# A change to a kernel

A Trainium2 kernel in Tile for eight cores. Each change is traced through the code before it is run; then its result is given, and at the end why.

## The inputs

From the reference program:

~~~python
kernel_name = 'mk_flamingo_gated_d1_seqx_r4_5e74d6'
~~~

The reference program's inputs, by name, type and shape, before any split over the cores:

~~~text
x: bfloat16 [4, 512, 512]
ctx_2048: bfloat16 [4, 512, 512]
g_xattn: bfloat16 [1]
g_ffn: bfloat16 [1]
L0_xattn_w: bfloat16 [512]
L0_xattn_u: bfloat16 [512]
L0_ffn_ln1_w: bfloat16 [512]
L0_ffn_ln2_w: bfloat16 [512]
L0_ffn_Wq: bfloat16 [512, 512]
L0_ffn_Wk: bfloat16 [512, 512]
L0_ffn_Wv: bfloat16 [512, 512]
L0_ffn_Wo: bfloat16 [512, 512]
L0_ffn_A: bfloat16 [512, 16]
L0_ffn_B: bfloat16 [16, 2048]
L0_ffn_W_in_base: bfloat16 [2048, 512]
L0_ffn_W_up_base: bfloat16 [2048, 512]
L0_ffn_W_down: bfloat16 [512, 2048]
~~~

## The kernel

This version passes the check below.

~~~python
import math
from contextlib import ExitStack
import concourse.bass as bass
import concourse.tile as tile
from concourse import mybir
from concourse.libnrt import (
    PhysicalAddress,
    get_dma_mask_from_physical,
    logical_to_physical_core_id,
)
from concourse.masks import make_identity
BF = mybir.dt.bfloat16
F32 = mybir.dt.float32
ACTF = mybir.ActivationFunctionType
ALU = mybir.AluOpType
AX = mybir.AxisListType
POOL = mybir.EngineType.Pool
PAIR_AXES = ("core_a", "core_b")
NEG = -1e38
LN_EPS = 1e-5
RMS_EPS = 1e-6
SLICE_AXES = ("hbm", "core_a", "core_b")
def input_shard_spec():
    return {
        "x": (PAIR_AXES, None, None),
        "ctx_2048": (PAIR_AXES, None, "hbm"),
        "L0_xattn_w": ("hbm",),
        "L0_xattn_u": ("hbm",),
        "L0_ffn_ln1_w": (PAIR_AXES,),
        "L0_ffn_Wq": ("hbm", PAIR_AXES),
        "L0_ffn_Wk": ("hbm", PAIR_AXES),
        "L0_ffn_Wv": ("hbm", PAIR_AXES),
        "L0_ffn_Wo": (None, "hbm"),
        "L0_ffn_B": (None, SLICE_AXES),
        "L0_ffn_W_in_base": (SLICE_AXES, None),
        "L0_ffn_W_up_base": (SLICE_AXES, None),
        "L0_ffn_W_down": (None, SLICE_AXES),
    }
def _phys(arm, rank):
    base = arm.logical - arm.logical % 8
    return logical_to_physical_core_id(base + rank, arm.node_id_4, trn_type="TRN2")
def _send(tc, cc, local, plan, after=None, last=()):
    for arm in tc.SwitchCoreId([POOL]):
        me = arm.logical % 8
        src_phys = _phys(arm, me)
        taken = 0
        transfers = []
        todo = []
        for dst_rank, dst, src, sem, count in plan(me):
            dst_phys = _phys(arm, dst_rank)
            todo.append((get_dma_mask_from_physical(src_phys, dst_phys), dst_phys, dst, src, sem, count))
        narrow = 0xFFFF
        for t in todo:
            narrow &= t[0]
        for allowed, dst_phys, dst, src, sem, count in sorted(todo, key=lambda t: bin(t[0]).count("1")):
            free = [e for e in range(16) if (allowed & ~taken) >> e & 1]
            pick = sorted(free, key=lambda e: (narrow >> e & 1, e))[:count]
            assert len(pick) == count
            mask = sum(1 << e for e in pick)
            taken |= mask
            pa = PhysicalAddress.from_phys(dst_phys)
            transfers.append(
                bass.RemoteDMATransfer(
                    dma_engine_mask=mask,
                    srcs=[src],
                    dsts=[bass.Dst(dst, rid=pa.rid, pnc=pa.pnc, write_sem=sem.sem)],
                    alu_op=bass.HOSTGEN_ALU_COPY,
                )
            )
        if transfers:
            cc.remote_dma_fused(transfers, local_sem=local)
            n = bin(taken).count("1")
            cc.wait_inc(local, n, acquire_for_writing=[p[2] for p in plan(me)],
                        block_collective=me in last)
        if after is not None:
            after(me)
def kernel(tc, ins, outs):
    nc = tc.nc
    out = outs[0]
    V, S, G, T = nc.vector, nc.scalar, nc.gpsimd, nc.tensor
    with ExitStack() as es:
        big = es.enter_context(tc.sbuf_pool(name="big", bufs=1))
        wk = es.enter_context(tc.sbuf_pool(name="wk", bufs=2))
        ps = es.enter_context(tc.psum_pool(name="ps", bufs=2))
        es.enter_context(tc.manual_schedule())
        def bt(shape, dt, name):
            return big.tile(shape, dt, name=name, tag=name)
        def pS(shape, dt, name):
            return ps.tile(shape, dt, name=name, tag="S", bufs=1)
        def pT0(shape, dt, name):
            return ps.tile(shape, dt, name=name, tag="T0", bufs=1)
        def pT1(shape, dt, name):
            return ps.tile(shape, dt, name=name, tag="T1", bufs=1)
        pTT = (pT0, pT1)
        def pF(shape, dt, name):
            return ps.tile(shape, dt, name=name, tag="F", bufs=2)
        px = pF
        S.preload_act_table_set("natural_log_exp_and_others")
        x_sb = bt([128, 4, 512], BF, "x_sb")
        xo_sb = bt([128, 4, 256], BF, "xo_sb")
        c_sb = bt([128, 4, 256], BF, "c_sb")
        vec = bt([9, 128], BF, "vec")
        gx = bt([128, 2], BF, "gx")
        wo_n = bt([128, 4, 256], BF, "wo_n")
        a_n = bt([128, 4, 16], BF, "a_n")
        wq_n = bt([128, 2, 128], BF, "wq_n")
        wk_n = bt([128, 2, 128], BF, "wk_n")
        wv_n = bt([128, 2, 128], BF, "wv_n")
        win_n = bt([128, 2, 512], BF, "win_n")
        wup_n = bt([128, 2, 512], BF, "wup_n")
        wd_n = bt([128, 4, 256], BF, "wd_n")
        xr = ins["x"][0].rearrange("(t p) c -> p t c", p=128)
        for t in range(4):
            nc.sync.dma_start(out=x_sb[:, t], in_=xr[:, t])
        nc.sync.dma_start(out=c_sb[:], in_=ins["ctx_2048"][0].rearrange("(t p) c -> p t c", p=128))
        nc.sync.dma_start(out=wq_n[:], in_=ins["L0_ffn_Wq"].rearrange("(t p) f -> p t f", p=128))
        nc.sync.dma_start(out=wk_n[:], in_=ins["L0_ffn_Wk"].rearrange("(t p) f -> p t f", p=128))
        nc.sync.dma_start(out=a_n[:], in_=ins["L0_ffn_A"].rearrange("(t p) f -> p t f", p=128))
        nc.sync.dma_start(out=wo_n[:], in_=ins["L0_ffn_Wo"].rearrange("(t p) f -> p t f", p=128))
        pid = nc.sync.partition_id()
        half = nc.sync.snap(pid % 2)
        hoff = nc.sync.snap(half * 256)
        poff = nc.sync.snap((1 - half) * 256)
        nc.sync.dma_start(out=xo_sb[:], in_=xr[:, :, bass.ds(hoff, 256)])
        nc.sync.dma_start(out=wv_n[:], in_=ins["L0_ffn_Wv"].rearrange("(t p) f -> p t f", p=128))
        nc.sync.dma_start(out=wup_n[:], in_=ins["L0_ffn_W_up_base"].rearrange("(t p) f -> p t f", p=128))
        nc.sync.dma_start(out=win_n[:], in_=ins["L0_ffn_W_in_base"].rearrange("(t p) f -> p t f", p=128))
        nc.sync.dma_start(out=wd_n[:], in_=ins["L0_ffn_W_down"].rearrange("(t p) f -> p t f", p=128))
        dpid = nc.vector.partition_id()
        dhalf = nc.vector.snap(dpid % 2)
        apid = nc.scalar.partition_id()
        x_off = [nc.vector.snap(dhalf * 256), nc.scalar.snap((apid % 2) * 256 + 128)]
        offs_half = [nc.vector.snap((1 - dhalf) * 256), nc.vector.snap(dhalf * 256)]
        ident = bt([128, 128], BF, "ident")
        G.memset(ident[:], 0.0)
        G.affine_select(out=ident[:], in_=ident[:], pattern=[[-1, 128]], compare_op=ALU.not_equal,
                        fill=1.0, base=0, channel_multiplier=1)
        nc.gpsimd.dma_start(out=vec[0:2], in_=ins["L0_xattn_w"].rearrange("(t p) -> t p", p=128))
        nc.gpsimd.dma_start(out=vec[2:4], in_=ins["L0_xattn_u"].rearrange("(t p) -> t p", p=128))
        nc.gpsimd.dma_start(out=vec[4:5], in_=ins["L0_ffn_ln1_w"].rearrange("(t p) -> t p", p=128))
        nc.gpsimd.dma_start(out=vec[5:9], in_=ins["L0_ffn_ln2_w"].rearrange("(t p) -> t p", p=128))
        nc.gpsimd.dma_start(out=gx[:, 0:1], in_=ins["g_xattn"][:].unsqueeze(0).to_broadcast([128, 1]))
        nc.gpsimd.dma_start(out=gx[:, 1:2], in_=ins["g_ffn"][:].unsqueeze(0).to_broadcast([128, 1]))
        epsb = bt([128, 1], F32, "epsb")
        V.memset(epsb[:], LN_EPS)
        ones = bt([128, 128], BF, "ones")
        V.memset(ones[:], 1.0 / 512.0)
        o_t = [bt([128, 516], F32, f"o{i}") for i in range(2)]
        pq_t = [bt([128, 2, 514], BF, f"pq{i}") for i in range(2)]
        for i in range(2):
            V.memset(o_t[i][:, 0:1], NEG)
            V.memset(pq_t[i][:, :, 0:1], 0.0)
        hm = bt([128, 4], F32, "hm")
        G.memset(hm[:], 1.0)
        G.affine_select(out=hm[:], in_=hm[:], pattern=[[-32, 4]], compare_op=ALU.is_ge,
                        fill=0.0, base=0, channel_multiplier=1)
        G.affine_select(out=hm[:], in_=hm[:], pattern=[[32, 4]], compare_op=ALU.is_ge,
                        fill=0.0, base=31, channel_multiplier=-1)
        wB = bt([128, 4, 2304], BF, "wB")
        wC = bt([128, 4, 2, 512], BF, "wC")
        wA = bt([128, 4, 656], BF, "wA")
        wAo = bt([128, 640], BF, "wAo")
        x1r = [bt([128, 2, 512], BF, f"x1r{i}") for i in range(2)]
        at_r = bt([128, 2, 64], F32, "at_r")
        pr = [bt([128, 256], BF, f"pr{i}") for i in range(4)]
        fin = [[bt([128, 4, 256], BF, f"fin{i}_{h}") for h in range(2)] for i in range(4)]
        mm = [bt([128, 4, 128], BF, f"mm{g}") for g in range(2)]
        sel = bt([128, 128], BF, "sel")
        vaug = bt([128, 4, 8, 17], BF, "vaug")
        mod = bt([128, 4, 4, 32], BF, "mod")
        mq = bt([128, 128], BF, "mq")
        mk = bt([128, 128], BF, "mk")
        def consts1():
            G.memset(mq[:], 0.0)
            G.affine_select(out=mq[:], in_=mq[:], pattern=[[-1, 128]], compare_op=ALU.is_ge,
                            fill=-1e30, base=0, channel_multiplier=1)
            G.memset(mk[:], 0.0)
            G.affine_select(out=mk[:], in_=mk[:], pattern=[[1, 128]], compare_op=ALU.is_ge,
                            fill=-1e30, base=0, channel_multiplier=-1)
            G.memset(sel[:], 0.0)
            for j in range(4):
                G.memset(sel[32 * j:32 * j + 1], 1.0)
            G.memset(vaug[:, :, :, 16:17], 1.0)
            for g in range(2):
                G.memset(mm[g][:].bitcast(F32), 0.0)
            G.memset(mod[:].bitcast(F32), 0.0)
        G.memset(wB[:, 0, 2048:2304].bitcast(F32), 0.0)
        consts1()
        cc = es.enter_context(
            tc.collective(
                replica_groups=[list(range(8))],
                shared_outs=[wA[:], wB[:], wC[:], x1r[0][:], x1r[1][:], at_r[:]] + [t[:] for t in pr + fin[0] + fin[1] + fin[2] + fin[3]],
                sems=21,
            )
        )
        sem_a, sem_b, sem_b2, sem_c, sem_x0, sem_x1, sem_at, sem_l, sem_a2 = cc.sems[:9]
        p_sems, f_sems = cc.sems[9:13], (cc.sems[13:17], cc.sems[17:21])
        for i in range(4):
            nc.sync.dma_start(out=wB[32 * i:32 * i + 16, 0, 2048:2304], in_=ins["L0_ffn_B"][:, :])
        def tr_to(src, name, alloc, cts=(0, 1), p=None):
            if p is None:
                p = alloc([128, 2, 512], BF, name)
            for ct in cts:
                for t in range(4):
                    T.transpose(p[:, ct, t * 128:(t + 1) * 128], src[:, t, ct * 128:(ct + 1) * 128], ident[:])
            return p
        vT = bt([128, 2, 512], BF, "vT")
        xT = bt([128, 2, 512], BF, "xT")
        st = bt([128, 4, 6], F32, "st")
        mv = bt([128, 4, 2], F32, "mv")
        for t in range(4):
            V.bn_stats(st[:, t], x_sb[:, t])
            if t:
                V.bn_aggr(mv[:, t - 1], st[:, t - 1])
        V.bn_aggr(mv[:, 3], st[:, 3])
        r1 = bt([128, 4], F32, "r1")
        S.activation(r1[:], mv[:, :, 1], ACTF.Ln, bias=epsb[:])
        S.activation(r1[:], r1[:], ACTF.Exp, scale=-0.5)
        def prep_qk():
            p = px([128, 512], BF, "pw1")
            for t in range(2):
                T.transpose(p[:, t * 128:(t + 1) * 128], wq_n[:, t], ident[:])
                T.transpose(p[:, 256 + t * 128:256 + (t + 1) * 128], wk_n[:, t], ident[:])
            S.activation(wAo[:, 0:512], p[:], ACTF.Copy, scale=l1s[:])
        vps = px([128, 16], BF, "vps")
        T.transpose(vps[:, 0:9], vec[:], ident[0:9, 0:9])
        vt = bt([128, 9], F32, "vt")
        V.tensor_copy(vt[:], vps[:, 0:9])
        cpos = bt([128, 2], F32, "cpos")
        cneg = bt([128, 2], F32, "cneg")
        l1s = bt([128, 1], F32, "l1s")
        V.scalar_tensor_tensor(cneg[:], vt[:, 0:2], -1.0, vt[:, 2:4], ALU.mult, ALU.subtract)
        V.tensor_tensor(cpos[:], vt[:, 0:2], vt[:, 2:4], ALU.add)
        V.tensor_scalar(l1s[:], vt[:, 4:5], 32.0 ** -0.25, None, ALU.mult)
        pc = tr_to(c_sb, "pc", px)
        ktok = bt([128, 4, 256], BF, "ktok")
        nmr = bt([128, 4], F32, "nmr")
        V.scalar_tensor_tensor(nmr[:], mv[:, :, 0], -1.0, r1[:], ALU.mult, ALU.mult)
        kT = [pS([128, 512], BF, "pk"), pT1([128, 512], BF, "pk")]
        for ct in range(2):
            for t in range(4):
                cs = slice(128 * ct, 128 * ct + 128)
                if ct == 0:
                    V.tensor_scalar(ktok[:, t, cs], x_sb[:, t, bass.ds(x_off[0], 128)], mv[:, t, 0:1], r1[:, t:t + 1],
                                    ALU.subtract, ALU.mult)
                else:
                    S.activation(ktok[:, t, cs], x_sb[:, t, bass.ds(x_off[1], 128)], ACTF.Identity,
                                 bias=nmr[:, t:t + 1], scale=r1[:, t:t + 1])
                T.transpose(kT[ct][:, t * 128:(t + 1) * 128], ktok[:, t, cs], ident[:])
        S.activation(vT[:], pc[:], ACTF.Copy)
        prep_qk()
        tg = bt([128, 2], F32, "tg")
        V.tensor_scalar(tg[:], gx[:], 2.0, 80.0, ALU.mult, ALU.min)
        S.activation(tg[:], tg[:], ACTF.Exp)
        def prep_x():
            pxx = tr_to(xo_sb, "pxx", px)
            S.activation(xT[:], pxx[:], ACTF.Copy)
        mbd = bt([128, 2, 4, 16], BF, "mbd")
        cmn = bt([128, 512], BF, "cmn")
        def prep_v1():
            p = px([128, 2, 16], F32, "pm")
            for i in range(2):
                for j in range(4):
                    T.matmul(p[:, i], lhsT=wo_n[:, j, i * 128:(i + 1) * 128], rhs=a_n[:, j], start=(j == 0), stop=(j == 3))
            V.tensor_tensor(mbd[:], p[:].unsqueeze(2).to_broadcast([128, 2, 4, 16]),
                            hm[:].unsqueeze(1).unsqueeze(3).to_broadcast([128, 2, 4, 16]), ALU.mult)
        def prep_v2():
            p = px([128, 128], F32, "pv_")
            for i in range(2):
                T.matmul(p[:, i * 64:(i + 1) * 64], lhsT=wv_n[:, i], rhs=mbd[:, i].rearrange("p a b -> p (a b)"),
                         start=True, stop=True)
            S.activation(wAo[:, 512:640], p[:], ACTF.Copy, scale=vt[:, 4:5])
        def prep_in1(i, alloc=px):
            p = alloc([128, 2, 512], BF, "pw2")
            for n in range(2):
                dk = 2 * i + n
                for t in range(2):
                    T.transpose(p[:, n, t * 128:(t + 1) * 128], wup_n[:, t, dk * 128:(dk + 1) * 128], ident[:])
                    T.transpose(p[:, n, 256 + t * 128:256 + (t + 1) * 128], win_n[:, t, dk * 128:(dk + 1) * 128], ident[:])
            return p
        def prep_in2(i, p, ns=(0, 1)):
            for n in ns:
                dk = 2 * i + n
                S.activation(wB[:, 0, dk * 512:(dk + 1) * 512], p[:, n], ACTF.Copy, scale=vt[:, 5 + dk:6 + dk])
        def prep_wd():
            p = px([128, 2, 512], BF, "pw3")
            for j in range(2):
                for dk in range(4):
                    T.transpose(p[:, j, dk * 128:(dk + 1) * 128], wd_n[:, dk, j * 128:(j + 1) * 128], ident[:])
            S.activation(wC[:, 0], p[:], ACTF.Copy, scale=tg[:, 1:2])
        def send_wA(c0, c1, sem):
            def plan(me):
                b, h = me // 2, me % 2
                return [(2 * c + h, wA[:, b, c0:c1], wAo[:, c0:c1], sem, 4) for c in range(4)]
            _send(tc, cc, sem_l, plan)
        def send_w(tile, sem, *cols):
            def plan(me):
                b, h = me // 2, me % 2
                return [(2 * (b ^ s) + h, tile[(slice(None), s, *cols)], tile[(slice(None), 0, *cols)], sem,
                         8 if s == 1 else 4) for s in range(1, 4)]
            _send(tc, cc, sem_l, plan)
        def warm(n, alloc=px, p=None):
            if p is None:
                p = alloc([128, 512], F32, "warm")
            for _ in range(n):
                T.matmul(p[:], lhsT=ident[:], rhs=vT[:, 0], start=True, stop=True)
        x1o = bt([128, 2, 512], BF, "x1o")
        W = [dict() for _ in range(2)]
        def f32t(name):
            return wk.tile([128, 512], F32, name=name, tag="f32", bufs=12)
        def w_scan(ct):
            o = o_t[ct]
            V.tensor_tensor_scan(o[:, 1:513], vt[:, ct:ct + 1].to_broadcast([128, 512]), kT[ct][:], NEG, ALU.add, ALU.max)
            g = f32t("g")
            V.scalar_tensor_tensor(g[:], o[:, 0:512], vt[:, ct:ct + 1], kT[ct][:], ALU.add, ALU.subtract)
            W[ct]["g"] = g
        def w_a2(ct):
            d = W[ct]
            m2, m1 = f32t("m2"), f32t("m1")
            V.tensor_scalar(m2[:], d["g"][:], 0.0, None, ALU.max)
            V.tensor_scalar(m1[:], d["g"][:], 0.0, None, ALU.min)
            d["m"] = (m2, m1)
        def w_a2b(ct):
            d = W[ct]
            m2, m1 = d["m"]
            d["e2"], d["a2"] = f32t("e2"), f32t("a2_")
            S.activation(d["e2"][:], m2[:], ACTF.Exp, scale=-1.0)
            S.activation(d["a2"][:], m1[:], ACTF.Exp)
        def w_ev2(ct):
            d = W[ct]
            d["ev2"] = f32t("ev2")
            G.tensor_tensor(d["ev2"][:], d["e2"][:], vT[:, ct], ALU.mult)
        def w_ae(ct):
            d = W[ct]
            mE, mA = f32t("mE"), f32t("mA")
            d["e"] = wk.tile([128, 512], BF, name="e", tag="b16", bufs=11)
            d["a"] = wk.tile([128, 512], BF, name="a", tag="b16", bufs=11)
            S.activation(mE[:], d["g"][:], ACTF.Relu, bias=cneg[:, ct:ct + 1])
            S.activation(d["e"][:], mE[:], ACTF.Exp, scale=-1.0)
            S.activation(mA[:], d["g"][:], ACTF.Relu, scale=-1.0, bias=cpos[:, ct:ct + 1])
            S.activation(d["a"][:], mA[:], ACTF.Exp, scale=-1.0)
            d["ev"] = wk.tile([128, 512], BF, name="ev", tag="b16", bufs=11)
            G.tensor_tensor(d["ev"][:], d["e"][:], vT[:, ct], ALU.mult)
        def w_ae1(ct):
            d = W[ct]
            d["den2"] = pTT[ct]([128, 2, 512], F32, "den")
            d["den"] = d["den2"][:, 0]
            T.matmul(d["den"][:], lhsT=ident[:], rhs=d["e"][:], start=True, stop=False)
        def w_ae2(ct):
            d = W[ct]
            d["num"] = (pS, pF)[ct]([128, 512], F32, "num")
            T.matmul(d["num"][:], lhsT=ident[:], rhs=d["ev"][:], start=True, stop=False)
        def w_q(ct):
            d = W[ct]
            V.tensor_tensor_scan(pq_t[ct][:, 1, 1:513], d["a2"][:], d["e2"][:], 0.0, ALU.mult, ALU.add)
        def w_q2(ct, tail=False):
            d = W[ct]
            if not tail:
                d["aq"] = wk.tile([128, 512], BF, name="aq", tag="b16", bufs=11)
                V.tensor_tensor(d["aq"][:], pq_t[ct][:, 1, 0:512], d["a"][:], ALU.mult)
                T.matmul(d["den"][:], lhsT=ident[:], rhs=d["aq"][:], start=False, stop=True)
                return
            ln = f32t("ln")
            S.activation(ln[:], d["den"][:], ACTF.Ln)
            d["rd"] = f32t("rd")
            S.activation(d["rd"][:], ln[:], ACTF.Exp, scale=-1.0)
        def w_p(ct):
            d = W[ct]
            V.tensor_tensor_scan(pq_t[ct][:, 0, 1:513], d["a2"][:], d["ev2"][:], 0.0, ALU.mult, ALU.add)
        def w_p2(ct):
            d = W[ct]
            d["ap"] = wk.tile([128, 512], BF, name="ap", tag="b16", bufs=11)
            (G, V)[ct].tensor_tensor(d["ap"][:], pq_t[ct][:, 0, 0:512], d["a"][:], ALU.mult)
        def w_p3(ct):
            d = W[ct]
            T.matmul(d["num"][:], lhsT=ident[:], rhs=d["ap"][:], start=False, stop=True)
        def w_y(ct):
            d = W[ct]
            y = wk.tile([128, 512], BF, name="y", tag="b16", bufs=11)
            V.scalar_tensor_tensor(y[:], d["num"][:], tg[:, 0:1], d["rd"][:], ALU.mult, ALU.mult)
            V.tensor_tensor(x1o[:, ct], y[:], xT[:, ct], ALU.add)
        def w_send(ct):
            sem = (sem_x0, sem_x1)[ct]
            def plan(me):
                b, h = me // 2, me % 2
                return [(2 * b + e, x1r[ct][:, h], x1o[:, ct], sem, 8) for e in range(2)]
            _send(tc, cc, sem_l, plan)
        w_scan(0)
        send_wA(0, 512, sem_a)
        prep_x()
        w_a2(0)
        prep_v1()
        V.tensor_scalar(tg[:], tg[:], 1.0, None, ALU.add)
        w_scan(1)
        w_a2b(0)
        w_ev2(0)
        w_ae(0)
        prep_v2()
        send_wA(512, 640, sem_a2)
        pw = [prep_in1(0)]
        w_ae1(0)
        warm(1, pT1)
        w_q(0)
        V.reciprocal(tg[:], tg[:])
        w_a2(1)
        V.tensor_scalar(tg[:], tg[:], -2.0, 1.0, ALU.mult, ALU.add)
        w_a2b(1)
        w_ev2(1)
        w_ae2(0)
        warm(3, pT1)
        w_p(0)
        w_q2(0)
        w_p2(0)
        w_ae(1)
        w_q2(0, True)
        w_q(1)
        w_ae1(1)
        warm(1, p=W[1]["den2"][:, 1])
        w_p3(0)
        w_ae2(1)
        warm(1, p=W[1]["den2"][:, 1])
        w_p(1)
        w_q2(1)
        w_p2(1)
        w_p3(1)
        w_y(0)
        w_send(0)
        w_q2(1, True)
        cc.wait_inc(sem_a, 16, acquire=[wA[:, :, 0:512]])
        cc.wait_inc(sem_a2, 16, acquire=[wA[:, :, 512:640]])
        pcm = pT0([128, 512], F32, "pcm")
        for dk in range(4):
            T.matmul(pcm[:], lhsT=ones[:], rhs=wA[:, dk, 0:512], start=(dk == 0), stop=(dk == 3))
        w_y(1)
        w_send(1)
        S.activation(cmn[:], pcm[:], ACTF.Copy, scale=-16.0)
        prep_in2(0, pw[0])
        warm(1, pS)
        pw.append(prep_in1(1, pT1))
        prep_in2(1, pw[1], (0,))
        send_w(wB, sem_b, slice(0, 1024))
        cc.wait_inc(sem_x0, 16, acquire=[x1r[0][:]])
        cc.wait_inc(sem_x1, 16, acquire=[x1r[1][:]])
        G.tensor_tensor(wA[:, :, 640:656], a_n[:], vt[:, 5:9].unsqueeze(2).to_broadcast([128, 4, 16]), ALU.mult)
        order = [0, 2, 1, 3]
        def x1(dk):
            return x1r[dk % 2][:, dk // 2]
        sq = [big.tile([128, 2, 512], BF, name=f"sq{i}", tag=("xo_sb", "ktok")[i]) for i in range(2)]
        mu_p = pS([128, 512], F32, "mu_p")
        ex_p = pF([128, 512], F32, "ex_p")
        qk = [a_([128, 2, 512], F32, "qk") for a_ in pTT]
        qk_c0 = (0, 256, 128, 384)
        mu = bt([128, 512], BF, "mu")
        musq = f32t("musq")
        def qk_mm(n, ct):
            c0 = qk_c0[n]
            for hh in range(2):
                dk = 2 * hh + ct
                T.matmul(qk[n // 2][:, n % 2], lhsT=wA[:, dk, c0:c0 + 128], rhs=x1(dk), start=ct == 0 and hh == 0, stop=False)
        def qk_fix(n):
            c0 = qk_c0[n]
            r = slice(32 * n, 32 * n + 32)
            T.matmul(qk[n // 2][:, n % 2], lhsT=cmn[r, c0:c0 + 128], rhs=mu[r, :], start=False, stop=True)
        def stat_mm(dst, src, ct):
            for hh in range(2):
                T.matmul(dst[:], lhsT=ones[:], rhs=src[:, hh], start=ct == 0 and hh == 0, stop=ct == 1 and hh == 1)
        for ct in range(2):
            V.tensor_tensor(sq[ct][:], x1r[ct][:], x1r[ct][:], ALU.mult)
        stat_mm(mu_p, x1r[0], 0)
        qk_mm(0, 0)
        stat_mm(ex_p, sq[0], 0)
        stat_mm(mu_p, x1r[1], 1)
        stat_mm(ex_p, sq[1], 1)
        S.activation(musq[:], mu_p[:], ACTF.Square, scale=math.sqrt(1.0 + RMS_EPS))
        S.activation(mu[:], mu_p[:], ACTF.Copy)
        prep_in2(1, pw[1], (1,))
        send_w(wB, sem_b2, slice(1024, 2304))
        qk_mm(0, 1)
        qk_mm(1, 0)
        qk_mm(1, 1)
        qk_fix(0)
        qk_fix(1)
        def qk_all(n):
            qk_mm(n, 0)
            qk_mm(n, 1)
        qk_all(2)
        var = f32t("var")
        V.scalar_tensor_tensor(var[:], ex_p[:], 1.0 + RMS_EPS, musq[:], ALU.mult, ALU.subtract)
        V.tensor_scalar(var[:], var[:], 0.0, LN_EPS * RMS_EPS, ALU.max, ALU.add)
        lv = f32t("lv")
        S.activation(lv[:], var[:], ACTF.Ln)
        xc = [bt([128, 2, 512], BF, f"xc{i}") for i in range(2)]
        xh_t = [bt([128, 2, 512], BF, f"xh{i}") for i in range(2)]
        def xh(dk):
            return xh_t[dk % 2][:, dk // 2]
        for ct in range(2):
            V.tensor_tensor(xc[ct][:], x1r[ct][:], mu[:].unsqueeze(1).to_broadcast([128, 2, 512]), ALU.subtract)
        sc = f32t("sc")
        S.activation(sc[:], lv[:], ACTF.Exp, scale=-0.5)
        scb = bt([128, 512], BF, "scb")
        S.activation(scb[:], lv[:], ACTF.Exp, scale=-0.5)
        qT = [bt([128, 512], BF, f"qT{g}") for g in range(2)]
        kTt = [bt([128, 512], BF, f"kT{g}") for g in range(2)]
        def qk_evac(g):
            V.tensor_tensor(qT[g][:], qk[g][:, 0], sc[:], ALU.mult)
            V.tensor_tensor(kTt[g][:], qk[g][:, 1], sc[:], ALU.mult)
        qk_evac(0)
        V.tensor_tensor(xh_t[0][:], xc[0][:], scb[:].unsqueeze(1).to_broadcast([128, 2, 512]), ALU.mult)
        up = big.tile([128, 8, 512], BF, name="up")
        hA = bt([128, 4, 16], F32, "hA")
        z = big.tile([128, 4, 512], BF, name="z", tag="x_sb")
        zo = bt([128, 4, 256], BF, "zo")
        zt = bt([128, 2, 512], BF, "zt")
        def z_rows():
            p = px([128, 2, 512], BF, "pz")
            for t in range(2):
                for dk in range(4):
                    T.transpose(p[:, t, dk * 128:(dk + 1) * 128], zo[:, dk, t * 128:(t + 1) * 128], ident[:])
            V.tensor_copy(zt[:], p[:])
        ST_OFF = {0: 0, 1: 512, 3: 896, 2: 1024}
        pTs = [None] * 2
        mxs = [None] * 2
        def s_chunk(g, c, alloc, mid=None):
            parts = (((3, 0),), ((2, 0), (0, 384)), ((1, 0),))[c]
            pp = [a_([128, 2, 512], F32, "sp") for a_ in alloc]
            for qt, c0 in parts:
                n = (qt + 1) * 128
                for j in range(4):
                    r = slice(32 * j, 32 * j + 32)
                    T.matmul(pp[j // 2][:, j % 2, c0:c0 + n], lhsT=qT[g][r, qt * 128:(qt + 1) * 128], rhs=kTt[g][r, 0:n],
                             start=(c0 == 0), stop=False)
            for a in range(2):
                for i in range(2):
                    for qt, c0 in parts:
                        n = (qt + 1) * 128
                        T.matmul(pp[a][:, i, c0 + n - 128:c0 + n], lhsT=ident[:], rhs=mq[:], start=False,
                                 stop=(qt, c0) == parts[-1])
                for qt, c0 in parts:
                    n = (qt + 1) * 128
                    V.tensor_reduce(mm[g][:, qt, 64 * a:64 * a + 33:32], pp[a][:, :, c0:c0 + n], axis=AX.X, op=ALU.max,
                                    negate=True)
                if a == 0 and mid is not None:
                    mid()
        def max_t(g, eng=S):
            p = px([128, 512], BF, "mp")
            for qt in range(4):
                T.transpose(p[:, qt * 128:(qt + 1) * 128], mm[g][:, qt], ident[:])
            mxs[g] = wk.tile([128, 512], BF, name="mx", tag="b16", bufs=11)
            if eng is S:
                S.activation(mxs[g][:], p[:], ACTF.Copy)
            else:
                V.tensor_copy(mxs[g][:], p[:])
            pTs[g] = wk.tile([128, 4, 1280], BF, name="pT")
        def st_chunk(g, c, alloc):
            parts = (((0, 0),), ((1, 0), (3, 384)), ((2, 0),))[c]
            base = (0, 512, 1024)[c]
            pp = [a_([128, 2, 512], F32, "stp") for a_ in alloc]
            tot = 0
            for kt, c0 in parts:
                n = 512 - 128 * kt
                tot += n
                for j in range(4):
                    r = slice(32 * j, 32 * j + 32)
                    T.matmul(pp[j // 2][:, j % 2, c0:c0 + n], lhsT=kTt[g][r, kt * 128:(kt + 1) * 128],
                             rhs=qT[g][r, kt * 128:512], start=(c0 == 0), stop=False)
                for j in range(4):
                    r = slice(32 * j, 32 * j + 32)
                    T.matmul(pp[j // 2][:, j % 2, c0:c0 + n], lhsT=sel[r, :], rhs=mxs[g][r, kt * 128:512],
                             start=False, stop=False)
            for a in range(2):
                for j in (2 * a, 2 * a + 1):
                    for kt, c0 in parts:
                        T.matmul(pp[a][:, j % 2, c0:c0 + 128], lhsT=ident[:], rhs=mk[:], start=False,
                                 stop=(kt, c0) == parts[-1])
                S.activation(pTs[g][:, 2 * a:2 * a + 2, base:base + tot], pp[a][:, :, 0:tot], ACTF.Exp)
        acc = bt([128, 4, 16], F32, "acc")
        at_s = bt([128, 64], F32, "at_s")
        def pv_mm(g):
            pT = pTs[g]
            p = px([128, 4, 4, 17], F32, "pvp")
            for j in range(4):
                for qt in range(4):
                    for kt in range(qt + 1):
                        c0 = ST_OFF[kt] + (qt - kt) * 128
                        T.matmul(p[:, j, qt], lhsT=pT[:, j, c0:c0 + 128], rhs=vaug[:, kt, 4 * g + j],
                                 start=(kt == 0), stop=(kt == qt))
            return p
        def pv_norm(g, p):
            rl = wk.tile([128, 4, 4], F32, name="rl")
            V.reciprocal(rl[:], p[:, :, :, 16])
            att = wk.tile([128, 4, 4, 16], F32, name="att")
            V.tensor_tensor(att[:], p[:, :, :, 0:16], rl[:].unsqueeze(3).to_broadcast([128, 4, 4, 16]), ALU.mult)
            V.tensor_reduce((acc[:].rearrange("p t r -> p (t r)") if g == 0 else at_s[:]),
                            att[:].rearrange("p h t r -> p (t r) h"), axis=AX.X, op=ALU.add)
            if g == 1:
                V.tensor_tensor(at_s[:], at_s[:], acc[:].rearrange("p t r -> p (t r)"), ALU.add)
        def ffn_in(which, dst, ft, eng):
            p = pF([128, 512], F32, "pf")
            s, n = ft // 2, ft % 2
            for m, dk in enumerate(order):
                c0 = dk * 512 + which * 256 + n * 128
                T.matmul(p[:], lhsT=wB[:, s, c0:c0 + 128], rhs=xh(dk), start=(m == 0), stop=(m == 3))
            if eng is S:
                S.activation(dst[:, ft], p[:], ACTF.Copy)
            else:
                V.tensor_copy(dst[:, ft], p[:])
        def U(ft, eng):
            ffn_in(0, up, ft, eng)
        def v_part(i):
            p = px([128, 2, 144], F32, "pvv")
            for n in range(2):
                t = 2 * i + n
                for m, dk in enumerate(order):
                    T.matmul(p[:, n], lhsT=xh(dk)[:, t * 128:(t + 1) * 128], rhs=wA[:, dk, 512:656], start=(m == 0), stop=(m == 3))
            S.activation(vaug[:, 2 * i:2 * i + 2, :, 0:16], p[:, :, 0:128].rearrange("p t (h r) -> p t h r", r=16), ACTF.Copy)
            S.activation(hA[:, 2 * i:2 * i + 2], p[:, :, 128:144], ACTF.Copy)
        gps = {}
        def pre(i, alloc, ns=(0, 1)):
            if i not in gps:
                gps[i] = alloc([128, 2, 512], F32, "pg")
            p = gps[i]
            for n in ns:
                for m, dk in enumerate(order):
                    c0 = dk * 512 + 256 + n * 128
                    T.matmul(p[:, n], lhsT=wB[:, i, c0:c0 + 128], rhs=xh(dk), start=(m == 0), stop=False)
        gp3 = [None, None]
        def pre3(n):
            p = gp3[n] = pF([128, 512], F32, "pg3")
            for m, dk in enumerate(order):
                c0 = dk * 512 + 256 + n * 128
                T.matmul(p[:], lhsT=wB[:, 3, c0:c0 + 128], rhs=xh(dk), start=(m == 0), stop=False)
        def xh1():
            V.tensor_tensor(xh_t[1][:], xc[1][:], scb[:].unsqueeze(1).to_broadcast([128, 2, 512]), ALU.mult)
        s_chunk(0, 0, (pS, pT0), xh1)
        qk_all(3)
        qk_fix(2)
        qk_fix(3)
        cc.wait_inc(sem_b, 16, acquire=[wB[:, 1:4, 0:1024]])
        cc.wait_inc(sem_b2, 16, acquire=[wB[:, 1:4, 1024:2304]])
        v_part(0)
        qk_evac(1)
        s_chunk(0, 1, (pS, pT0))
        v_part(1)
        lr = f32t("lr")
        S.activation(lr[:], var[:], ACTF.Ln, bias=epsb[:], scale=1.0 / (1.0 + RMS_EPS))
        rs = bt([128, 512], BF, "rs")
        S.activation(rs[:], lr[:], ACTF.Exp, scale=-0.5)
        U(0, S)
        s_chunk(0, 2, (pT1, pS))
        rsg = bt([128, 512], BF, "rsg")
        V.tensor_scalar(rsg[:], rs[:], tg[:, 1:2], None, ALU.mult)
        for ct in range(2):
            for hh in range(2):
                zz = wk.tile([128, 512], BF, name="zz", tag="b16", bufs=11)
                G.tensor_tensor(zz[:], xc[ct][:, hh], rsg[:], ALU.mult)
                G.tensor_tensor(z[:, 2 * hh + ct], zz[:], x1r[ct][:, hh], ALU.add)
        nc.sync.dma_start(out=zo[:], in_=z[:, :, bass.ds(poff, 256)])
        U(1, S)
        s_chunk(1, 0, (pT0, pT1))
        prep_wd()
        send_w(wC, sem_c)
        cc.wait_inc(sem_c, 16, acquire=[wC[:, 1:4]])
        U(2, S)
        s_chunk(1, 1, (pS, pT0))
        max_t(0)
        U(3, S)
        s_chunk(1, 2, (pT1, pS))
        U(4, S)
        st_chunk(0, 0, (pT0, pT1))
        max_t(1, V)
        U(5, V)
        st_chunk(0, 1, (pS, pT0))
        U(6, V)
        st_chunk(0, 2, (pT1, pS))
        U(7, V)
        st_chunk(1, 0, (pT0, pT1))
        p0 = pv_mm(0)
        pv_norm(0, p0)
        st_chunk(1, 1, (pS, pT0))
        z_rows()
        st_chunk(1, 2, (pT1, pS))
        pre(0, pT0, (0,))
        p1 = pv_mm(1)
        pv_norm(1, p1)
        def plan_at(me):
            b, h = me // 2, me % 2
            return [(2 * b + e, at_r[:, h], at_s[:], sem_at, 8) for e in range(2)]
        _send(tc, cc, sem_l, plan_at)
        cc.wait_inc(sem_at, 16, acquire=[at_r[:]])
        S.preload_act_table_set("silu_and_others")
        pre(0, pT0, (1,))
        pre(1, pT1)
        asum = bt([128, 64], F32, "asum")
        V.tensor_tensor(asum[:], at_r[:, 0], at_r[:, 1], ALU.add)
        S.activation(asum[:], asum[:], ACTF.Tanh)
        mod1 = bt([128, 4, 16], BF, "mod1")
        V.scalar_tensor_tensor(mod1[:].rearrange("p t r -> p (t r)"), asum[:], 0.1,
                               hA[:].rearrange("p t r -> p (t r)"), ALU.mult, ALU.mult)
        V.tensor_copy(mod[:, :, :, 0:16], mod1[:].unsqueeze(2).to_broadcast([128, 4, 4, 16]))
        p = px([128, 512], BF, "pmt")
        for t in range(4):
            T.transpose(p[:, t * 128:(t + 1) * 128], mod[:, t].rearrange("p a b -> p (a b)"), ident[:])
        mT = bt([128, 512], BF, "mT")
        V.tensor_copy(mT[:], p[:])
        gu = bt([128, 8, 512], BF, "gu")
        def gate(i):
            p = [gps[i][:, n] for n in range(2)] if i < 3 else [gp3[n][:] for n in range(2)]
            for n in range(2):
                r = slice(64 * (i % 2) + 32 * n, 64 * (i % 2) + 32 * n + 32)
                T.matmul(p[n], lhsT=wB[r, i, 2048 + n * 128:2048 + (n + 1) * 128], rhs=mT[r, :], start=False, stop=True)
            sg = wk.tile([128, 2, 512], BF, name="sg")
            if i < 3:
                S.activation(sg[:], gps[i][:], ACTF.Silu)
            else:
                for n in range(2):
                    S.activation(sg[:, n], p[n], ACTF.Silu)
            for hh in range(2):
                V.tensor_tensor(gu[:, 2 * i:2 * i + 2, bass.ds(offs_half[hh], 256)], sg[:, :, 256 * hh:256 * hh + 256],
                                up[:, 2 * i:2 * i + 2, 256 * hh:256 * hh + 256], ALU.mult)
        own_alloc = (pS, pF, pT1, pS)
        oth_alloc = (pT0, pT1, pF, pT0)
        own, oth = {}, {}
        def down(u, mine, fts):
            tok, c0 = u // 2, 256 * (u % 2)
            d, slot = (own, 2 + tok) if mine else (oth, tok)
            if u not in d:
                d[u] = (own_alloc if mine else oth_alloc)[u]([128, 256], F32, "po")
            for ft in fts:
                T.matmul(d[u][:], lhsT=gu[:, ft, slot * 128:(slot + 1) * 128], rhs=wC[:, ft // 2, ft % 2, c0:c0 + 256],
                         start=(ft == 0), stop=(ft == 7))
        part = [bt([128, 256], BF, f"part{i}") for i in range(4)]
        def send_part(u):
            V.tensor_tensor(part[u][:], oth[u][:], zt[:, u // 2, 256 * (u % 2):256 * (u % 2) + 256], ALU.add)
            def plan(me):
                return [(me ^ 1, pr[u][:], part[u][:], p_sems[u], 8)]
            _send(tc, cc, sem_l, plan, last=(0,) if u == 3 else ())
            cc.wait_inc(p_sems[u], 8, acquire=[pr[u][:]])
        def send_fin(u):
            V.tensor_tensor(fin[u][0][:, 0], own[u][:], pr[u][:], ALU.add)
            def plan(me):
                h, slot = me // 4, me % 4
                return [(0, fin[u][h][:, slot], fin[u][0][:, 0], f_sems[h][u], 8)] if me else []
            _send(tc, cc, sem_l, plan, last=range(1, 8) if u == 3 else ())
        def wait_fin(u):
            def after(me):
                if me == 0:
                    cc.wait_inc(f_sems[0][u], 24, acquire=[fin[u][0][:, 1:4]])
                    cc.wait_inc(f_sems[1][u], 32, acquire=[fin[u][1][:]])
            _send(tc, cc, sem_l, lambda me: [], after)
        orr = out[:, :, :].flatten().rearrange("(r t p f) -> p r t f", r=8, t=2, p=128)
        def store(u, h):
            c0 = 256 * (u % 2)
            with tc.If(pid == 0):
                nc.sync.dma_start(out=orr[:, 4 * h:4 * h + 4, u // 2, c0:c0 + 256], in_=fin[u][h][:])
        pre(2, pS, (0,))
        gate(0)
        gate(1)
        pre(2, pS, (1,))
        gate(2)
        pre3(0)
        pre3(1)
        gate(3)
        for u, mine in ((0, False), (1, False), (0, True)):
            down(u, mine, range(6))
        down(0, False, (6, 7))
        send_part(0)
        down(1, False, (6, 7))
        send_part(1)
        down(0, True, (6, 7))
        down(1, True, range(8))
        send_fin(0)
        send_fin(1)
        down(2, False, range(8))
        send_part(2)
        down(3, False, range(8))
        send_part(3)
        down(2, True, range(8))
        send_fin(2)
        down(3, True, range(8))
        send_fin(3)
        for u in range(4):
            wait_fin(u)
        for u, h in ((0, 0), (0, 1), (1, 0), (1, 1), (2, 0), (2, 1), (3, 0), (3, 1)):
            store(u, h)
~~~

## The check

Each version is built for the chip and then run in the instruction-level simulator with its race detector on. The run must end, and the outputs must be finite and agree with the reference within bounds. A version can fail by a data race, a semaphore race, a deadlock, NaN or inf, wrong values, a read of memory that it has not written, or a refusal by the build. The simulator fills memory that was never written with NaN and refuses most reads of bytes that still belong to an earlier tile. Tile gives a tile its slot at its first write; tiles of one tag take their slots in the order in which the code first writes them, while other ready work may be reordered; a deadlock over slots is found when the kernel is built.

## Change 1, to the kernel above

~~~diff
--- before.py
+++ after.py
@@ -174,9 +174,9 @@
             G.memset(mq[:], 0.0)
             G.affine_select(out=mq[:], in_=mq[:], pattern=[[-1, 128]], compare_op=ALU.is_ge,
                             fill=-1e30, base=0, channel_multiplier=1)
-            G.memset(mk[:], 0.0)
+            G.memset(mk[:], 1e30)
             G.affine_select(out=mk[:], in_=mk[:], pattern=[[1, 128]], compare_op=ALU.is_ge,
-                            fill=-1e30, base=0, channel_multiplier=-1)
+                            fill=0.0, base=0, channel_multiplier=-1)
             G.memset(sel[:], 0.0)
             for j in range(4):
                 G.memset(sel[32 * j:32 * j + 1], 1.0)
@@ -566,13 +566,16 @@
                 for j in range(4):
                     r = slice(32 * j, 32 * j + 32)
                     T.matmul(pp[j // 2][:, j % 2, c0:c0 + n], lhsT=sel[r, :], rhs=mxs[g][r, kt * 128:512],
-                             start=False, stop=False)
+                             start=False, stop=(kt, c0) == parts[-1])
             for a in range(2):
-                for j in (2 * a, 2 * a + 1):
-                    for kt, c0 in parts:
-                        T.matmul(pp[a][:, j % 2, c0:c0 + 128], lhsT=ident[:], rhs=mk[:], start=False,
-                                 stop=(kt, c0) == parts[-1])
-                S.activation(pTs[g][:, 2 * a:2 * a + 2, base:base + tot], pp[a][:, :, 0:tot], ACTF.Exp)
+                hs = slice(2 * a, 2 * a + 2)
+                S.activation(pTs[g][:, hs, base:base + tot], pp[a][:, :, 0:tot], ACTF.Exp)
+                if len(parts) == 1:
+                    d = pTs[g][:, hs, base:base + 128]
+                    V.tensor_tensor(d, d, mk[:].unsqueeze(1).to_broadcast([128, 2, 128]), ALU.min)
+                else:
+                    d = pTs[g][:, hs, base:base + 768].rearrange("p j (k c) -> p j k c", k=2)[:, :, :, 0:128]
+                    V.tensor_tensor(d, d, mk[:].unsqueeze(1).unsqueeze(1).to_broadcast([128, 2, 2, 128]), ALU.min)
         acc = bt([128, 4, 16], F32, "acc")
         at_s = bt([128, 64], F32, "at_s")
         def pv_mm(g):
~~~

### Trace

1. The diff, hunk by hunk.
- `consts1`: `mk` (bf16 [128,128], SBUF, written by `G`) is filled with 1e30, and its select fill becomes 0.0.
- `st_chunk`, sel matmul: `stop` becomes true on the last part. PSUM tiles `pp[0]`, `pp[1]` (tags S, T0, T1).
- `st_chunk`, second loop: the `ident`/`mk` matmuls are removed. `S.activation` keeps the same regions, with `hs` as the head slice.
- New `V.tensor_tensor(d, d, mk..., ALU.min)` on `pTs[g]`, in two shapes. No pool tag, semaphore or tile is added.

2. The mask content. `pattern=[[1, 128]]`, `channel_multiplier=-1`, `is_ge` gives the test c - p >= 0; where it fails, the fill is written. The sense of the select is fixed by `ident`, where `not_equal` with `fill=1.0` puts ones exactly where the test is false. So `mk[p,c]` is 1e30 for c >= p and 0.0 for c < p. In `st_chunk`, `lhsT=kTt[g][r, kt*128:...]` puts keys on the partitions, and `rhs=qT[g][r, kt*128:512]` puts queries in the columns, starting at the diagonal block. Keeping query >= key is causal, and it is the same triangle that had 0.0 before. 1e30 is within bf16 range.

3. Is `mk` used elsewhere with its old meaning? The other names are `wk_n`, `kTt`, `ktok` and `mq`. `s_chunk` uses `rhs=mq[:]`, which still holds -1e30. The only reader of `mk` was the removed matmul, and the only one now is the new `V` line.

4. Accumulation groups, single part, chunk 0: `parts = ((0, 0),)`, n = 512. For j = 0 the qk matmul writes `pp[0][:,0,0:512]` with `start=True`, and the sel matmul follows over the same columns with `start=False, stop=True`. Each `pp` tile is [128,2,512] fp32, so `j % 2` selects a whole 2 KiB bank and each j owns one. Chunk 2: `((2, 0),)`, n = 256, same order.

5. Two parts, chunk 1: `((1, 0), (3, 384))`. Part (1,0): n = 384, start true, sel with stop false. Part (3,384): n = 128, `c0 == 0` is false, so there is no second clear of the bank. The Trainium skill's PSUM page says a matmul without `first_mm` overwrites where the bit is clear and adds where it is set. Columns 384:512 had their bits cleared by part (1,0), so qk overwrites and sel adds. The stop falls on the sel matmul at 384:512. Could columns 0:384, which never see a stop, be a problem? On that page `last_mm` behaves as 0x0, so data are unaffected. The removed code also put its last stop on columns 384:512 of this chunk, so the stop marks cover no less than before.

6. Row tiles. The 32-row operands `r = slice(32*j, ...)` put different j in different row groups, which the page warns must not meet in one bank. Bank (j//2, j%2) receives only row group j within a chunk, from both qk and sel. Removing the 128-row `ident` matmuls adds no second row group. When T0 passes from `pp[0]` to `pp[1]` in the next chunk, the new tile needs the slot, which is released only after the `S.activation` reads. That closes the reuse.

7. The activation. It reads `pp[a][:, :, 0:tot]`, now ordered after the sel matmuls of that tile by Tile's dependency on `pp[a]`. For a = 0 the written heads are 0:2, for a = 1 heads 2:4. tot is 512, 512, 256, giving columns 0:512, 512:1024, 1024:1280 of `pTs`, as before.

8. Indices of the new min.
- Chunk 0: `d` = columns 0:128; kt 0's diagonal, `ST_OFF[0] = 0`.
- Chunk 2: base 1024, columns 1024:1152; `ST_OFF[2] = 1024`.
- Chunk 1: `base:base + 768` = 512:1280, split k = 2, c = 384: blocks 512:896 and 896:1280. The cut `0:128` leaves 512:640 and 896:1024, matching `ST_OFF[1] = 512` and `ST_OFF[3] = 896`.
Does the 768-wide slice read 1024:1280 before chunk 2 writes it? The final `[:, :, :, 0:128]` ends at 1024, so it does not. The slice ends at 1280, the tile's last column, so it is also in bounds.

9. Operand legality. `d` has free strides 1280, 384, 1: three free dimensions. The passing `mbd` product has broadcast inputs over [128,2,4,16] that also need three. `mk[:].unsqueeze(1).unsqueeze(1)` is [128,1,1,128], broadcast to [128,2,2,128], equal to `d`. All operands are bf16 SBUF starting at partition 0, so the VectorE quadrant warning does not apply. Output and first input are the same pattern, so each element is read at the address it is written to, and the port-split warning concerns a shifted overlap. `min` accumulates nothing.

10. Values. Masked entries previously gave exp(about -1e30) = 0; now min(exp(...), 0) = 0. Kept entries satisfy score <= row max up to rounding, so exp is near 1 or less and min with 1e30 leaves it. Masked entries are not bounded by `mxs`, which covers allowed keys only: can exp overflow? It needs a masked score about 88 above the allowed maximum. Inputs to q and k are normalised by `sc` and scaled by `32.0 ** -0.25` each; the weights' spread is in `setup_float32`, not printed. Even an inf becomes min(inf, 0) = 0, so no inf reaches `pv_mm`; only a check on intermediates could object.

11. Ordering. `V` min on heads `hs` waits for the `S.activation` that wrote them and for `mk` from `G`. `pv_mm` reads `pT[:, j, c0:c0+128]` after both writers, through Tile's tracking of `pTs[g]`. The a = 1 activation touches other heads, and chunk 1's min and chunk 2's activation touch disjoint columns.

12. Could the added `V` work close a cycle? V's neighbours include `max_t(1, V)`, the copies in `U(5..7, V)` and `z_rows`, and `pv_norm`. Each min waits on an `S` exp that waits on earlier matmuls; those matmuls wait on slots freed by earlier exps or reduces. `pv_mm(0)` on `T` waits for mins of g = 0, all issued earlier on V and dependent only on earlier T work. The min holds no PSUM tile, and `pT` has two buffers for its two tiles. Every edge points back in the written order, so no cycle forms.

13. Weighing. No fault was found. The riskiest new access is the chunk 1 strided min, closed by `[:, :, :, 0:128]` against `ST_OFF` 512 and 896. What remains is overflow in masked entries before the min, which the min itself zeroes. The forecast is a pass.

Verdict before the run: it passes the check (chance of passing: 90 in 100).

### Result

The version produced NaN or inf.

~~~text
concourse.bass_interp.WorkerFailure: Worker process crashed during simulation: 5 (exit code 1), 6 (exit code 1), 7 (exit code 1)
Worker 5 raised bass_rust.NonfiniteError: dt.float32@stp_7868_set:[[1024, 128], [1, 1024]]_acted has 922 nonfinite elements, 0.70343017578125%
(The other workers' errors are in this exception's `raised`, and on stderr.)
~~~

## Trying a fix

Step 10 names the fault but dismisses it: without the mask before `ACTF.Exp`, masked scores overflow. The message counts 922 nonfinite elements in the activated fp32 `stp` tile, [128, 1024], before the later `min`. The repair must mask the scores in PSUM before exp, still on `V`.

~~~diff
--- before.py
+++ after.py
@@ -177,5 +177,5 @@
             G.memset(mk[:], 1e30)
             G.affine_select(out=mk[:], in_=mk[:], pattern=[[1, 128]], compare_op=ALU.is_ge,
-                            fill=0.0, base=0, channel_multiplier=-1)
+                            fill=-1e30, base=0, channel_multiplier=-1)
             G.memset(sel[:], 0.0)
             for j in range(4):
@@ -570,11 +570,8 @@
             for a in range(2):
                 hs = slice(2 * a, 2 * a + 2)
+                for kt, c0 in parts:
+                    d = pp[a][:, :, c0:c0 + 128]
+                    V.tensor_tensor(d, d, mk[:].unsqueeze(1).to_broadcast([128, 2, 128]), ALU.min)
                 S.activation(pTs[g][:, hs, base:base + tot], pp[a][:, :, 0:tot], ACTF.Exp)
-                if len(parts) == 1:
-                    d = pTs[g][:, hs, base:base + 128]
-                    V.tensor_tensor(d, d, mk[:].unsqueeze(1).to_broadcast([128, 2, 128]), ALU.min)
-                else:
-                    d = pTs[g][:, hs, base:base + 768].rearrange("p j (k c) -> p j k c", k=2)[:, :, :, 0:128]
-                    V.tensor_tensor(d, d, mk[:].unsqueeze(1).unsqueeze(1).to_broadcast([128, 2, 2, 128]), ALU.min)
         acc = bt([128, 4, 16], F32, "acc")
         at_s = bt([128, 64], F32, "at_s")
~~~

Masked scores become -1e30 or lower before exp and give 0; kept scores meet 1e30 and stay unchanged. Each `min` has one PSUM input, one SBUF mask and an fp32 output, which VectorE may write to PSUM. Tile orders matmuls, `min` and exp on `pp[a]`. No tile or slot is added. The new risk is `V` joining the chain that releases the PSUM slots, but every wait still points back in program order. Chance of passing: 91 in 100.

The patched version passed the check.

The pass confirms that masking before `ACTF.Exp` cures the overflow; the patched version was not run on a chip. The mask of `st_chunk` stays off TensorE; `s_chunk` still adds `mq` there. Given up is the post-exp `min`: each exp now waits for `V`, and chunk 1 needs two mins per half. "The repair must mask the scores in PSUM before exp" is too strong: any upper bound on the masked scores that keeps exp finite would do, with the later `min` kept.

## Why change 1 failed

The rule that decides the case comes from the message: the activation's own result must be finite, whatever a later instruction makes of it. Before the change the `ident`/`mk` matmuls met it, by adding -1e30 to the masked scores ahead of `Exp`.

On a chip only the checker objects: by the code, min(inf, 0) is 0 before `pv_mm` reads the tile (not run).

The trace in hindsight. Step 10 reached the place and closed it wrongly. It argued "Even an inf becomes min(inf, 0) = 0" and set aside "only a check on intermediates could object". The check lists "NaN or inf" among the failures without limiting it to the outputs, so the later min could not close the question; only a bound on the exponent's input could, and none is printed.

The early query rows show the risk. Query 0's maximum covers key 0 alone, while 127 masked keys of its diagonal block went to `Exp` unbounded. The normalisation by `sc` and `32.0 ** -0.25` limits no score difference to 88. The size of the weights was not printed, so the overflow could be seen as a serious possibility, not computed.

Step 13 repeated the error with "which the min itself zeroes". The triangle, the indices and the stop flags in steps 2 to 8 hold; the patched version reuses that triangle, with -1e30 in place of 0.0.

To carry over. When a causal mask moves from before an exponential to after it, check that the subtracted maximum also covers the masked entries. If it does not, and nothing else keeps their exponentials finite, a later min does not help where intermediates must be finite.
